# A change to a kernel

A Trainium2 kernel in raw Bass. Each change is traced through the code before it is run; then its result is given, and at the end why.

## The inputs

From the reference program:

~~~python
kernel_name = 'mk_gnn_resnorm_d2_gnn_r8_c708e9'
~~~

The reference program's inputs, by name, type and shape:

~~~text
x: float32 [12500, 128]
src: int32 [200000]
dst: int32 [200000]
edge_attr3_1x32: float32 [200000, 1, 32]
edge_type_5: int32 [200000]
edge_weight1: float32 [200000, 1]
L0_gnn_w1: float32 [640, 128]
L0_gnn_b1: float32 [640]
L0_gnn_g1: float32 [128]
L0_gnn_be1: float32 [128]
L0_gnn_w2: float32 [640, 128]
L0_gnn_b2: float32 [640]
L0_gnn_g2: float32 [128]
L0_gnn_be2: float32 [128]
L1_gnn_W_in: float32 [128, 128]
L1_gnn_Wf1: float32 [32, 128]
L1_gnn_bf1: float32 [128]
L1_gnn_Wf2: float32 [128, 128]
L1_gnn_bf2: float32 [128]
L1_gnn_Wo1: float32 [128, 128]
L1_gnn_bo1: float32 [128]
L1_gnn_Wo2: float32 [128, 128]
L1_gnn_bo2: float32 [128]
~~~

## The kernel

This version passes the check below. Parts that the changes do not touch are left out, as marked.

~~~python
import numpy as np
import concourse.bass as bass
from concourse import mybir
from contextlib import ExitStack
N, E, D, T, RBF = 12500, 200000, 128, 5, 32
EPS = 1e-5
P = 128
TD = T * D
WINDOW = 128
GROUP_TILES = 4
GROUP_EDGES = GROUP_TILES * P
HALF_TILES = 2 * GROUP_TILES
ITER_TILES = 2 * HALF_TILES
COLS_HALF = HALF_TILES * P
ITERS = -(-E // (ITER_TILES * P))
HALVES = 2 * ITERS + 2
TILES = ITERS * ITER_TILES
GATHER_SLOTS = 4
# ... lines 19 to 21 left out
COLS = TILES + GATHER_SLOTS * HALF_TILES
LAST_TILES = -(-E // P) - (TILES - HALF_TILES)
# ... lines 24 to 54 left out
CHUNKS_IN = CHUNKS - 1
CHUNK_ITERS = ITERS - CHUNKS_IN
RAW_ITERS = (5, 5)
RAW_TILES = max(RAW_ITERS) * ITER_TILES
RAW_TWICE = 2 * 16
TURNED = CHUNKS
RAW_BEFORE = (0, RAW_ITERS[0] * ITER_TILES)
FIRST_STEPS = BESIDE * STEP_SLOTS
STEP_STARTS = [(start - FIRST_ITERS) * STEP_SLOTS for start in PART_ENDS[:-1]] + [FIRST_STEPS]
STEPS = FIRST_STEPS + STEPS_IN[-1]
STEPS_KEPT = [end - start for start, end in zip(STEP_STARTS, STEP_STARTS[1:] + [STEPS])]
STEP_LOOPS = (STEPS_IN[-1] - 2) // STEP_SLOTS
STEP_COLS = STEPS + 7
FAR = 1.0e6
EXP_LN_SET = 6
CONSTANTS = 18
assert 0 < LAST_TILES <= GROUP_TILES
assert ITERS % 2 == 0 and all(end % 2 == 0 for end in PART_ENDS) and CHUNK_ITERS % 2 == 0
assert all(2 * n + 2 * n * ITER_TILES - RAW_TWICE + 6 <= 2 * CHUNK_ITERS for n in RAW_ITERS)
assert X_COLS * X_PARTS == N and X_COLS % BN_CHUNK == 0 and GROUPS % 4 == 0
assert all(kept >= n for kept, n in zip(STEPS_KEPT, STEPS_IN)) and FIRST_STEPS <= WIDE and TABLE_ITERS < FIRST_ITERS and HOT <= WIDE and 4 * LOOP4Y == OUT_SLOTS * LOOP8Y == CHUNKS - 1
def gnn_program(nc, dram, out):
    f32, bf16, i32, i16, u8 = mybir.dt.float32, mybir.dt.bfloat16, mybir.dt.int32, mybir.dt.int16, mybir.dt.uint8
    ALU, ACT, AX = mybir.AluOpType, mybir.ActivationFunctionType, mybir.AxisListType
    ds = bass.ds
    ctx = ExitStack()
    with ctx:
        def sb(name, shape, dt=f32):
            return ctx.enter_context(nc.sbuf_tensor(name, shape, dt))
        def pb(name, shape):
            return ctx.enter_context(nc.psum_tensor(name, shape, f32))
        def sem(name):
            return ctx.enter_context(nc.semaphore(name))
        table = [nc.dram_tensor(f"messages_{i}", (NPAD, TD), f32).ap() for i in range(2)]
        node_rows = nc.dram_tensor("node_rows", (NPAD, D), f32).ap()
        htable = nc.dram_tensor("h_in", (NBUF, D), f32).ap()
        x1_rows = nc.dram_tensor("x1_rows", (CHUNKS * P, WIDE), f32).ap()
        sorted_rows = nc.dram_tensor("sorted_rows", (TILES * P, ROW), f32).ap()
        dst_rows = nc.dram_tensor("dst_rows", (RANGE_PARTS + 1, 4 * GROUP_EDGES), i16).ap()
        base_dram = nc.dram_tensor("group_base", (RANGE_PARTS, 4), i32).ap()
        span_dram = nc.dram_tensor("group_span", (RANGE_PARTS, 4), i32).ap()
        buf_x = sb("buf_x", [P, NBUF])
        buf_a = sb("buf_a", [P, NBUF])
        src_idx = sb("src_idx", [P, COLS], i32)
        msg_idx = sb("msg_idx", [P, COLS], i32)
        dst_local = sb("dst_local", [P, COLS])
        cutoff = sb("cutoff", [P, COLS])
        base_row = sb("base_row", [1, GROUPS + 4], i32)
        base_bc = sb("base_bc", [P, GROUPS], i32)
        span_bc = sb("span_bc", [P, GROUPS], i32)
        flag_f = sb("flag_f", [P, 1])
        flag_i = sb("flag_i", [P, 1], i32)
        edge_rows = sb("edge_rows", [P, 2 * HALF_TILES * ROW])
        onehot = sb("onehot", [P, 2, HALF_TILES, WINDOW])
        work = sb("work", [P, 10 * WIDE])
        x_onehot = sb("x_onehot", [P, GROUP_TILES, WIDE])
        x_rem = sb("x_rem", [P, GROUP_TILES])
        h_stage = sb("h_stage", [P, 2, P])
        ones_d = sb("ones_d", [P, P])
        iota_f = sb("iota_f", [P, WIDE])
        part_i = sb("part_i", [P, 1], i32)
        part_f = sb("part_f", [P, 1])
        w_types = [sb(f"w_types_{i}", [P, TD]) for i in range(2)]
        b_types = [sb(f"b_types_{i}", [P, TD]) for i in range(2)]
        gamma = [sb(f"gamma_{i}", [P, 1]) for i in range(2)]
        beta = [sb(f"beta_{i}", [P, 1]) for i in range(2)]
        w_in = sb("w_in", [P, D])
        ident = sb("ident", [P, P])
        wf1 = sb("wf1", [2 * RBF, D])
        bf1 = sb("bf1", [P, 1])
        bf1_below = sb("bf1_below", [P, 1])
        wf2 = sb("wf2", [P, D])
        bias, filter_bias = (sb(name, [1, D]) for name in ("bias", "filter_bias"))
        bias_parts, filter_parts = (sb(name, [1, 3, D], bf16) for name in ("bias_parts", "filter_parts"))
        bias_rows, filter_rows = (sb(name, [3, D], bf16) for name in ("bias_rows", "filter_rows"))
        ones_rows = sb("ones_rows", [3, P], bf16)
        cut_stage = sb("cut_stage", [P, 2, HALF_TILES])
        wo1 = sb("wo1", [P, D])
        bo1 = sb("bo1", [P, 1])
        wo2 = sb("wo2", [P, D])
        src_high = sb("src_high", [P, COLS], bf16)
        earlier = sb("earlier", [P, P], bf16)
        ones_b = sb("ones_b", [P, P], bf16)
        first_place = sb("first_place", [P, PARTS, HOT])
        block_end = sb("block_end", [P, PARTS])
        block_end_i = sb("block_end_i", [P, 1], i32)
        beyond_blocks = sb("beyond_blocks", [P, 1])
        bn_mv = sb("bn_mv", [P, 2])
        bn_scale = sb("bn_scale", [P, 1])
        bn_shift = sb("bn_shift", [P, 1])
        bn_tmp = sb("bn_tmp", [P, 2])
        eps_col = sb("eps_col", [P, 1])
        zero_col = sb("zero_col", [P, 1])
        half_col = sb("half_col", [P, 1])
        bn_cols = [first_place[:, 0, 0:N // BN_CHUNK * 6], work[:, 0:N // BN_CHUNK * 6]]
        bn_raw = [c.rearrange("p (c s) -> p c s", s=6) for c in bn_cols]
        ln_cols = msg_idx[:, 0:OUT_SLOTS * 40].bitcast(f32)
        ln_raw = ln_cols[:, 0:OUT_SLOTS * 24].rearrange("p (c s) -> p c s", s=6)
        ln_mv = ln_cols[:, OUT_SLOTS * 24:OUT_SLOTS * 32].rearrange("p (c s) -> p c s", s=2)
        ln_log, ln_rstd = (ln_cols[:, OUT_SLOTS * (32 + 4 * i):OUT_SLOTS * (36 + 4 * i)] for i in range(2))
        half_cols = HALF_TILES * D
        gathered = [[c.rearrange("p (t n) -> p t n", t=HALF_TILES) for c in (
            edge_rows[:, 0:half_cols], edge_rows[:, half_cols:2 * half_cols],
            spare[:, at:at + half_cols], spare[:, at + half_cols:at + 2 * half_cols])]
            for spare, at in ((buf_x, RAW_ITERS[0] * ITER_TILES * P), (buf_a, RAW_ITERS[1] * ITER_TILES * P or 3 * WIDE))]
        raw_rows = [c[:, 0:RAW_TILES * P].rearrange("p (t n) -> p t n", n=P) for c in (buf_x, buf_a)]
        row_stages = [buf_a[:, i * WIDE:(i + 1) * WIDE] for i in range(6, CHUNKS)] + [
            x_onehot[:, 2, :], x_onehot[:, 3, :], work[:, 8 * WIDE:9 * WIDE], work[:, 9 * WIDE:10 * WIDE],
            edge_rows[:, 3 * WIDE + P:4 * WIDE + P], onehot[:, :, :, :].rearrange("p h t n -> p (h t n)")[:, COLS:COLS + 2 * P]]
        y_row_stage = buf_x[:, (CHUNKS - 1) * WIDE:CHUNKS * WIDE]
        masks_apart = GROUPS // T
        raw_masks = [c.rearrange("p (n t) -> p n t", t=T) for c in (
            span_bc[:, 0:masks_apart * T].bitcast(f32),
            cut_stage[:, :, :].rearrange("p h t -> p (h t)")[:, 0:(RAW_TILES - masks_apart) * T])]
        raw_type = x_onehot[:, 1, P:P + RAW_TILES]
        raw_picked = work[:, 2320 + TD:2320 + 2 * TD].rearrange("p (t d) -> p t d", t=T)
        raw_hot = work[:, WIDE:WIDE + COLS_HALF].rearrange("p (t n) -> p t n", n=WINDOW)
        msg_halves = [c[:, h * HALF_TILES * ROW:(h + 1) * HALF_TILES * ROW].rearrange("p (t n) -> p t n", t=HALF_TILES)
                      for c in (edge_rows, buf_a[:, MSG_COLS:MSG_COLS + 2 * HALF_TILES * ROW]) for h in range(2)]
        out_rows = work[:, 0:SLOTS * TD].rearrange("p (q n) -> p q n", q=SLOTS)
        stage5 = work[:, :].rearrange("p (a j n) -> p a j n", a=5, j=2)
        abs_z, relu_z, log_z, soft = (stage5[:, a] for a in range(4))
        soft_halves = [stage5[:, 3], stage5[:, 2]]
        high_hot = work[:, SLOTS * TD:SLOTS * TD + 2 * HOT].bitcast(bf16).rearrange("p (h j n) -> p h j n", h=2, j=2)
        picked = work[:, 3 * WIDE:3 * WIDE + 2 * HOT].rearrange("p (j n) -> p j n", j=2)
        lane_counts = first_place[:, 1:PARTS, :].rearrange("p a n -> p (a n)").bitcast(bf16)[:, 0:PARTS * HOT].rearrange(
            "p (i n) -> p i n", i=PARTS)
        place_stage = work[:, SLOTS * TD + 3 * HOT:SLOTS * TD + 3 * HOT + 2 * HALF_TILES].rearrange("p (h t) -> p h t", h=2)
        x1_stage = buf_a[:, 2 * WIDE:3 * WIDE]
        rows_in = buf_a[:, 2 * WIDE:2 * WIDE + STEP_SLOTS * GROUP_TILES * ROW].rearrange("p (q t n) -> p q t n", q=STEP_SLOTS, t=GROUP_TILES)
        x_in, squares, centred = (work[:, i * WIDE:(i + 1) * WIDE] for i in range(3))
        square_sum, sd, rstd = (buf_a[:, NPAD + 8 * i:NPAD + 4 + 8 * i] for i in range(3))
        h_rows = buf_a[:, 8 * WIDE:9 * WIDE]
        y_rows = [c[:, i * WIDE:(i + 1) * WIDE] for c in (edge_rows, onehot[:, :, :, :].rearrange("p h t n -> p (h t n)"))
                  for i in range(4)]
        dst_bc = buf_a[:, 0:COLS_HALF].bitcast(i16).rearrange("p (h n) -> p h n", h=2)
        h_win = buf_a[:, 7168:7680].rearrange("p (h j n) -> p h j n", h=2, j=2)
        x_dst = buf_a[:, 7680:8192]
        x_h = buf_a[:, 5632:5632 + P]
        places = msg_idx
        f_sb = buf_a[0:2 * RBF, 16 * WIDE:16 * WIDE + 2 * GROUP_EDGES].rearrange("p (h n) -> p h n", h=2)
        spread = onehot[:, :, :, :].rearrange("p h t n -> p h (t n)")
        step_hot = [work[:, i * WIDE:(i + 1) * WIDE].rearrange("p (t n) -> p t n", t=GROUP_TILES) for i in (2, 3, 8, 9)]
        window_at = dst_local[:, 0:STEP_COLS]
        step_group = dst_local[0:1, STEP_COLS:2 * STEP_COLS].bitcast(i32)
        step_column = src_high[0:1, 0:2 * STEP_COLS].bitcast(i32)
        x1_in = buf_a[:, 12 * WIDE:16 * WIDE].rearrange("p (q n) -> p q n", q=4)
        spare_hots = [x_onehot[:, 2 * i:2 * i + 2, :].rearrange("p a (t n) -> p (a t) n", n=WINDOW) for i in range(2)]
        hots = [onehot[:, 0], onehot[:, 1]] + spare_hots
        dst_groups = buf_a[0:RANGE_PARTS, 0:4 * GROUP_EDGES].bitcast(i32).rearrange("p (g n) -> p g n", g=4)
        dst_short = buf_a[0:RANGE_PARTS, 4 * GROUP_EDGES:6 * GROUP_EDGES].bitcast(i16)
        dst_tiles = onehot[:, :, :, :].rearrange("p h t n -> p (h t n)")[:, 0:COLS].bitcast(i32)
        src_split = onehot[:, :, :, :].rearrange("p h t n -> p (h t n)")[:, 0:COLS].bitcast(i32)
        type_tiles = edge_rows[:, 0:COLS].bitcast(i32)
        block_counts = [x_onehot[:, i, 0:HOT] for i in range(2)] + [onehot[:, :, :, :].rearrange("p h t n -> p (h t n)")[:, 0:HOT]]
        block_ends, end_column = x_onehot[:, 2, 0:HOT], x_onehot[:, 3, 0:HIGH]
        step_reached = x_onehot[:, 3, HIGH:HIGH + (STEPS + 2) // 2].bitcast(bf16)
        iota_i = x_onehot[:, 0, :].bitcast(i32)
        range_f = x_onehot[0:RANGE_PARTS, 1, 0:8].rearrange("p (a g) -> p a g", a=2)
        range_i = x_onehot[0:RANGE_PARTS, 1, 8:16].bitcast(i32).rearrange("p (a g) -> p a g", a=2)
        off_f = x_onehot[0:RANGE_PARTS, 1, 16:24].rearrange("p (a g) -> p a g", a=2)
        limits = x_onehot[0:RANGE_PARTS, 1, 24:27]
        banks = pb("banks", [P, 8 * WIDE])
        ps_a = [banks[:, 2 * i * WIDE:2 * (i + 1) * WIDE] for i in range(3)]
        ps_b = [banks[:, (4 + i) * WIDE:(5 + i) * WIDE] for i in range(4)]
        ps_z = [ps_a[0][:, j * WIDE:(j + 1) * WIDE] for j in range(2)]
        ps_w = [ps_a[1][:, j * WIDE:(j + 1) * WIDE] for j in range(2)]
        sum_banks = 2 * (ps_b[3], ps_a[0][:, WIDE:2 * WIDE])
        ps_sums = [[bank[:, j * WINDOW:(j + 1) * WINDOW] for j in range(2)] for bank in sum_banks]
        lanes = ps_a[2][:, 0:2 * HOT].rearrange("p (j n) -> p j n", j=2)
        ps_extra = ps_b[2]
        ps_node_rows = ps_w
        ps_raw, ps_raw_turned = ps_a[1][:, 0:TD], ps_a[0][:, 0:P]
        raw_biased = ps_raw.rearrange("p (t d) -> p t d", t=T)
        ps_raw_sums = [ps_b[2][:, (2 + j) * WINDOW:(3 + j) * WINDOW] for j in range(2)]
        ps_counts = [bank[:, 0:HOT] for bank in ps_b[2:4] + [ps_a[0][:, WIDE:2 * WIDE]]]
        ps_before = [bank[:, 0:HOT] for bank in ps_b[0:2] + [ps_a[0][:, 0:WIDE]]]
        ps_steps = [ps_b[2][:, start:start + n] for start, n in zip(STEP_STARTS[:-1], STEPS_KEPT)] + [ps_b[3][:, 0:STEPS_KEPT[-1]]]
        ps_seg = [ps_b[2][:, 0:P], ps_b[0][:, 0:P], ps_b[1][:, 0:P], ps_w[1][:, 0:P], ps_w[0][:, 0:P]]
        beside_bank = [0, 1, 2, 0]
        ps_h, ps_c = ps_b[0:2], ps_b[2:4]
        ps_mean, ps_hrows, ps_xrows = ps_w[0], ps_w[1], ps_b[2]
        ps_iota = ps_a[2][:, 2 * HOT:2 * HOT + WINDOW]
        ps_step_iota = ps_b[3][:, WIDE - P:WIDE]
        ps_part = ps_b[3][:, WIDE - P - 1:WIDE - P]
        ps_bias = ps_b[2][0:1, 0:D]
        s_range_in, s_edges_in, s_const_in = sem("range_in"), sem("edges_in"), sem("const_in")
        s_x_in = [sem(f"x_in_{i}") for i in range(X_PARTS)]
        s_iota, s_setup = sem("iota_made"), sem("setup_step")
        s_range_out, s_range_back = sem("range_and_short_rows_stored"), sem("range_back")
        s_parts_in, s_bias_split, s_bias_passed = sem("bias_rows_in"), sem("bias_split"), sem("first_bias_through_second_filter")
        s_bn, s_bn_sd = [sem(f"bn_step_{i}") for i in range(2)], sem("bn_sd")
        s_h_ready = [sem(f"h_ready_{i}") for i in range(2)]
        s_mm_done = [sem(f"transform_done_{i}") for i in range(2)]
        s_row_ready = [sem(f"rows_ready_{i}") for i in range(2)]
        s_row_out = [sem(f"rows_out_{q}") for q in range(SLOTS)]
        s_clear = sem("acc_cleared")
        s_gather = [[sem(f"gathered_{h}_{j}") for j in range(2)] for h in range(GATHER_SLOTS)]
        s_onehot = [sem(f"onehot_ready_{i}") for i in range(2)]
        s_agg = [sem(f"agg_ready_{i}") for i in range(2)]
# ... lines 255 to 294 left out
        AHEAD = 3
        def scattered(uses):
            return uses * (16 * HALF_TILES)
        RANGE_LINKS = 14
        def rows_out(rnd, q, stores=None):
            each = len(range(q, BLOCKS, SLOTS))
            return ((each if stores is None else stores) + (1 + rnd * each)) * 16
        def first_turn(p, slot):
            return (2 * RAW_ITERS[p] - slot + GATHER_SLOTS - 1) // GATHER_SLOTS
        def gathers(p, slot, j, turn):
            missing = 0 if slot < GATHER_SLOTS - 1 else GROUP_TILES - LAST_TILES if j == 0 else GROUP_TILES
            done = (turn + (1 - first_turn(p, slot))) * GROUP_TILES - (missing if isinstance(turn, int) and turn == PAIRS - 1 else 0)
            return (done + p * ((PAIRS - first_turn(0, slot)) * GROUP_TILES - missing)) * 16
# ... lines 308 to 312 left out
        def raw_half(p, k):
            t = raw_tile(p, k)
            return t // HALF_TILES if t is not None and t % HALF_TILES == HALF_TILES - 1 else None
# ... lines 316 to 322 left out
        def _(sp):
# ... lines 324 to 364 left out
            def load_attributes(h, half):
                sp.dma_start(f_sb[:, h, :], dram["attr"][ds(half * (2 * RBF), 2 * RBF), :]).then_inc(s_f_in[h], 16)
            def load_ends(h, half):
                sp.dma_start(dst_bc[:, h, :], dst_flat[0:1, ds(half * COLS_HALF, COLS_HALF)].broadcast_to([P, COLS_HALF])
# ... lines 369 to 392 left out
            def load_windows(h, bases):
                for j in range(2):
                    sp.dma_start(h_win[:, h, j, :], htable[ds(bases[j], WINDOW), :]).then_inc(s_win_in[h], 16)
            def load_bases(r):
                return nc.values_load_multi_w_load_instructions(
                    base_row[0:1, ds(r * 4, 4)], engines=[mybir.EngineType.SP], min_val=0, max_val=N - WINDOW,
                    skip_runtime_bounds_check_because="computed as a minimum with N - WINDOW")[1]
            bases = load_bases(0)
            flag = nc.sync.value_load(flag_i[0:1, 0:1], min_val=0, max_val=1)
            def first_windows():
                for h in range(2):
                    load_windows(h, bases[2 * h:2 * h + 2])
# ... lines 405 to 419 left out
            def refill(beyond):
                def refill_step(r, adding, last_turn=False, opening=False):
                    bases = load_bases(r + 1)
                    for h in range(2):
# ... lines 424 to 438 left out
                        load_windows(h, bases[2 * h:2 * h + 2])
# ... lines 440 to 500 left out
        def _(pool):
            nc.gpsimd.iota(iota_i, [[1, WIDE]], base=0, channel_multiplier=0).then_inc(s_iota, 1)
            nc.gpsimd.iota(part_i[:, :], [[0, 1]], base=0, channel_multiplier=1).then_inc(s_iota, 1)
            def gather_pass(p, source, last_wait):
                for s, v in last_wait:
                    pool.wait_ge(s, v)
                for half in range(2 * RAW_ITERS[p], 2 * ITERS):
                    h = half % GATHER_SLOTS
                    if half >= 2 * RAW_ITERS[p] + GATHER_SLOTS:
                        pool.wait_ge(s_agg[p], half + (1 - 2 * RAW_ITERS[p] - GATHER_SLOTS))
                    for t in range(LAST_TILES if half == 2 * ITERS - 1 else HALF_TILES):
                        nc.gpsimd.indirect_dma_start(
                            gathered[p][h][:, t, :], None, source,
                            bass.IndirectOffsetOnAxis(ap=msg_idx[:, half * HALF_TILES + t:half * HALF_TILES + t + 1], axis=0),
# ... lines 515 to 557 left out
            def scatter_rows(r, u):
                for h in range(2):
                    pool.wait_ge(s_tagged, r * 2 + (h + 1))
                    for j in range(2):
                        pool.wait_ge(s_msg, r * 4 + (2 * h + j + 1 + SLOT2))
                        for t in range(j * GROUP_TILES, (j + 1) * GROUP_TILES):
                            column = r * ITER_TILES + h * HALF_TILES + t
# ... lines 565 to 587 left out
        def _(act):
# ... lines 589 to 653 left out
            def convolution_step(r):
                for h in range(2):
                    k, slot = r * 2 + h, r % 2 * 2 + h
                    act.wait_ge(s_cut, k + 4)
                    if r >= 2:
                        act.wait_ge(s_scat[slot], scattered(r // 2))
                    for j in range(2):
                        act.wait_ge(s_hexp, k * 2 + (j + 1))
                        for t in range(GROUP_TILES):
                            i = j * GROUP_TILES + t
                            last = nc.scalar.activation(msg_halves[slot][:, i, 0:D], ps_h[j][:, t * D:(t + 1) * D], ACT.Copy,
# ... lines 665 to 707 left out
        def _(dve):
            chain_sem, chain_at = None, 0
            def begin_chain(s, at=0):
                nonlocal chain_sem, chain_at
                chain_sem, chain_at = s, at
# ... lines 713 to 725 left out
            link(nc.vector.tensor_scalar(range_i[:, 0, :], range_f[:, 0, :], float(N - WINDOW), None, ALU.min))
            link(nc.vector.tensor_tensor(range_f[:, 1, :], range_f[:, 1, :], range_i[:, 0, :], ALU.subtract))
            link(nc.vector.tensor_copy(limits[:, 2:3], part_i[0:RANGE_PARTS, :]))
            link(nc.vector.tensor_scalar(limits[:, 0:1], limits[:, 2:3], float(WIDE), float(-WIDE * (CHUNK_ITERS - 1)),
                                         ALU.mult, ALU.add))
            link(nc.vector.tensor_scalar(limits[:, 1:2], limits[:, 2:3], float(N), float((CHUNKS_IN - 1) * WIDE - WINDOW),
# ... lines 732 to 737 left out
            def set_up():
# ... lines 739 to 754 left out
                link(nc.vector.tensor_scalar(flag_i[:, :], flag_f[:, :], float(WINDOW), None, ALU.is_ge))
# ... lines 756 to 806 left out
            def build_onehot(p, half, slot):
                shape = [P, HALF_TILES, WINDOW]
                nc.vector.tensor_tensor(
                    hots[slot], ps_iota.unsqueeze(1).broadcast_to(shape),
                    dst_local[:, ds(half * HALF_TILES, HALF_TILES)].unsqueeze(2).broadcast_to(shape),
                    ALU.is_equal).then_inc(s_onehot[p], 1)
            def build_high(p, it, h):
                shape = [P, HALF_TILES, HIGH]
                nc.vector.tensor_tensor(
                    high_hot[:, h, :, :].rearrange("p j (t n) -> p (j t) n", t=GROUP_TILES),
                    ps_iota[:, 0:HIGH].unsqueeze(1).broadcast_to(shape),
                    src_high[:, ds(it * ITER_TILES + h * HALF_TILES, HALF_TILES)].unsqueeze(2).broadcast_to(shape),
# ... lines 819 to 845 left out
            def keep_places(it, h, k):
                dve.wait_ge(s_placed, k + (1 + SLOT2))
                nc.vector.tensor_copy(places[:, ds(it * ITER_TILES + h * HALF_TILES, HALF_TILES)], place_stage[:, h, :]
# ... lines 849 to 883 left out
            def step_table():
                begin_chain(s_table)
                dve.wait_ge(s_steps, PARTS)
                for i, (n, first) in enumerate(zip(STEPS_KEPT, STEP_STARTS)):
                    at, group = window_at[:, first:first + n], step_group[0:1, first:first + n]
                    link(nc.vector.tensor_scalar(at, ps_steps[i], float(P), float(NPAD - P), ALU.mult, ALU.min))
                    link(nc.vector.tensor_copy(step_column[0:1, first:first + n], at[0:1, :]))
# ... lines 891 to 898 left out
            def accumulate(p, acc, r, h, j, bases, slot):
                g = (r - RAW_ITERS[p]) * 4 + (2 * h + j)
                dve.wait_ge(s_agg[p], (r - RAW_ITERS[p]) * 2 + (h + 1))
                dve.wait_ge(s_acc[p], g + SUMS)
                at = acc[:, ds(bases[2 * h + j], WINDOW)]
                nc.vector.tensor_tensor(at, at, ps_sums[slot][j], ALU.add).then_inc(s_acc[p], 1)
            def beyond_window(p, acc, r, h):
                for j in range(2):
# ... lines 907 to 914 left out
                    nc.vector.scalar_tensor_tensor(out=x_rem[:, :], in0=cols, scalar=float(WINDOW),
# ... lines 916 to 918 left out
                    with dve.Fori(0, WIDE_STEPS) as b:
# ... lines 920 to 928 left out
                        at = acc[:, ds(b * WIDE, WIDE)]
                        nc.vector.tensor_tensor(at, at, ps_extra[:, :], ALU.add)
                    nc.vector.drain()
            def load_bases(r):
                return nc.values_load_multi_w_load_instructions(
                    base_row[0:1, ds(r * 4, 4)], engines=[mybir.EngineType.DVE], min_val=0, max_val=N - WINDOW,
                    skip_runtime_bounds_check_because="computed as a minimum with N - WINDOW")[1]
# ... lines 936 to 976 left out
            def ranked_with(p, k):
                raw = 2 * RAW_ITERS[p]
                n = k - raw
                first = n + min(n // HALF_TILES, raw)
                return range(first, first + 1 + (n % HALF_TILES == HALF_TILES - 1 and n // HALF_TILES < raw))
            def bias_raw(p, t):
                n = RAW_BEFORE[p] + t
                dve.wait_ge(s_raw_mm, n + 1)
                if n:
                    dve.wait_ge(s_raw_picked, n)
                nc.vector.tensor_tensor(raw_biased, raw_biased,
                                        b_types[p][:, :].rearrange("p (t d) -> p t d", t=T), ALU.add).then_inc(s_raw_biased, 1)
            def pick_raw(p, t):
                n = RAW_BEFORE[p] + t
                dve.wait_ge(s_raw_biased, n + 1)
                if n:
                    dve.wait_ge(s_raw_rows, n)
                mask = raw_masks[t >= masks_apart][:, t % masks_apart, :]
                nc.vector.tensor_tensor(raw_picked, raw_biased, mask.unsqueeze(2).broadcast_to([P, T, D]),
                                        ALU.mult).then_inc(s_raw_picked, 1)
            def message_raw(p, t):
                dve.wait_ge(s_raw_picked, RAW_BEFORE[p] + t + 1)
                nc.vector.tensor_reduce(raw_rows[p][:, t, :], raw_picked.rearrange("p t d -> p d t"), AX.X, ALU.add
                                        ).then_inc(s_raw_rows, 1)
            def onehot_raw(p, half):
                n = RAW_BEFORE[p] // HALF_TILES + half
                if n:
                    dve.wait_ge(s_raw_agg, n)
                shape = [P, HALF_TILES, WINDOW]
                nc.vector.tensor_tensor(
                    raw_hot, ps_iota.unsqueeze(1).broadcast_to(shape),
                    dst_local[:, half * HALF_TILES:(half + 1) * HALF_TILES].unsqueeze(2).broadcast_to(shape),
                    ALU.is_equal).then_inc(s_raw_hot, 1)
            def accumulate_raw(p, acc, half, added):
                bases = nc.values_load_multi_w_load_instructions(
                    base_row[0:1, 2 * half:2 * half + 2], engines=[mybir.EngineType.DVE], min_val=0, max_val=N - WINDOW,
                    skip_runtime_bounds_check_because="computed as a minimum with N - WINDOW")[1]
                dve.wait_ge(s_acc[p], added + SUMS)
                n = RAW_BEFORE[p] // HALF_TILES + half
                dve.wait_ge(s_raw_agg, n + 1)
                for j in range(2):
                    if n or j:
                        dve.wait_ge(s_raw_acc, 2 * n + j)
                    at = acc[:, ds(bases[j], WINDOW)]
                    nc.vector.tensor_tensor(at, at, ps_raw_sums[j], ALU.add).then_inc(s_raw_acc, 1)
                dve.wait_ge(s_raw_acc, 2 * n + 2)
            def raw_beyond(p, acc):
                for half in range(2 * RAW_ITERS[p]):
                    for t in range(half * HALF_TILES, (half + 1) * HALF_TILES):
                        bias_raw(p, t)
                        pick_raw(p, t)
                        message_raw(p, t)
                    onehot_raw(p, half)
                    rank_half(p, half // 2, half % 2, 0)
                    accumulate_raw(p, acc, half, 0)
# ... lines 1032 to 1037 stand in the diff
                if beyond:
                    ranked = ()
                    build_onehot(p, k + 1, 1 - h)
                    rank_half(p, r, h, i)
                else:
                    ranked = ranked_with(p, k)
                    if k + AHEAD < 2 * ITERS:
                        build_onehot(p, k + AHEAD, (2 * u + h + AHEAD) % 4)
                    if t is not None:
                        bias_raw(p, t)
                    if raw_half(p, k - 2) is not None:
                        onehot_raw(p, raw_half(p, k - 2))
                    if p == 1 and k == 2 * ITERS - 1:
                        accumulate(p, acc, r, h, 0, bases, 2 * u + h)
                        last_y()
                    for m in ranked:
                        if p == 1 and m // 2 in PART_STARTS[1:] and m % 2 == 0:
                            load_lanes(PART_STARTS.index(m // 2))
                        rank_half(p, m // 2, m % 2, part_of(m // 2))
                        if p == 1 and m != ranked[-1]:
                            keep_places(m // 2, m % 2, m)
                    if t is not None:
                        pick_raw(p, t)
                closing = isinstance(r, int) and r == ITERS - 1 and h == 1
# ... lines 1062 to 1069 stand in the diff
                else:
# ... lines 1071 to 1077 stand in the diff
                whole = end // 2 - (end == ITERS)
                for r in range(first, first + first % 2):
                    bases = load_bases(r)
                    for h in range(2):
                        round_half(p, acc, r, r % 2, h, i, bases, beyond)
                for r2 in turns(dve, (first + 1) // 2, whole, beyond):
                    for u in range(2):
                        r = r2 * 2 + u
                        bases = load_bases(r)
                        for h in range(2):
                            round_half(p, acc, r, u, h, i, bases, beyond)
                for r in range(2 * whole, end):
                    bases = load_bases(r)
                    for h in range(2):
                        round_half(p, acc, r, r % 2, h, i, bases, beyond)
            def hots_ahead(p):
                for half in range(2 * RAW_ITERS[p], 2 * RAW_ITERS[p] + AHEAD):
                    build_onehot(p, half, half % GATHER_SLOTS)
            def count_beyond():
                build_onehot(0, 2 * RAW_ITERS[0], 0)
                raw_beyond(0, buf_a)
                for i in range(PARTS):
                    round_loop(0, buf_a, max(RAW_ITERS[0], PART_STARTS[i]), PART_ENDS[i], i, True)
                dve.wait_ge(s_acc[0], GROUPS - 1 - 4 * RAW_ITERS[0] + SUMS)
                with dve.Fori(0, CHUNKS_IN) as c:
                    node_stats(1, buf_a, c)
            def count_round():
                hots_ahead(0)
                round_loop(0, buf_a, RAW_ITERS[0], CHUNK_ITERS, None, False)
                for r2 in turns(dve, CHUNK_ITERS // 2, PAIRS):
                    for u in range(2):
                        r = r2 * 2 + u
                        bases = load_bases(r)
                        dve.wait_ge(s_acc[0], (r - RAW_ITERS[0]) * 4 + SUMS)
                        node_stats(1, buf_a, r - CHUNK_ITERS)
                        for h in range(2):
                            round_half(0, buf_a, r, u, h, None, bases, False)
            def rank_beyond():
                build_onehot(1, 2 * RAW_ITERS[1], 0)
                raw_beyond(1, buf_x)
                for i in range(PARTS):
                    if i:
                        load_lanes(i)
                    round_loop(1, buf_x, max(RAW_ITERS[1], PART_STARTS[i]), PART_ENDS[i], i, True)
                dve.wait_ge(s_acc[1], GROUPS - 1 - 4 * RAW_ITERS[1] + SUMS)
                y_chunk(0)
                centre(0)
                with dve.Fori(1, CHUNKS_IN) as m:
                    scale_rows(m - 1)
                    y_chunk(m)
                    centre(m)
                last_y()
            def chunk_step(r, u, first):
                m = r - CHUNK_ITERS
                bases = load_bases(r)
                if not first:
                    scale_rows(m - 1)
                dve.wait_ge(s_acc[1], (r - RAW_ITERS[1]) * 4 + SUMS)
                y_chunk(m)
                round_half(1, buf_x, r, u, 0, None, bases, False)
                centre(m)
                round_half(1, buf_x, r, u, 1, None, bases, False)
            def rank_round():
                hots_ahead(1)
                round_loop(1, buf_x, RAW_ITERS[1], CHUNK_ITERS, None, False)
                for u in range(2):
                    chunk_step(CHUNK_ITERS + u, u, u == 0)
                for r2 in turns(dve, CHUNK_ITERS // 2 + 1, PAIRS):
                    for u in range(2):
                        chunk_step(r2 * 2 + u, u, False)
            def round_pass(p):
                dve.wait_ge(s_clear, 2 * p + 2)
                dve.wait_ge(s_row_ready[p], BLOCKS + SLOT3)
                nc.vector.tensor_copy(ps_iota, iota_f[:, 0:WINDOW]).then_inc(s_ps_iota, 1)
# ... lines 1152 to 1187 left out
            def stage_cutoff(it, h):
                nc.vector.tensor_copy(cut_stage[:, h, :],
                                      cutoff[:, ds(it * ITER_TILES + h * HALF_TILES, HALF_TILES)]).then_inc(s_cut, 1)
            def spread_beyond(r, h):
                with dve.Fori(0, 2) as j:
# ... lines 1193 to 1199 left out
                    nc.vector.scalar_tensor_tensor(out=x_dst, in0=dst, scalar=float(WINDOW), in1=x_onehot[:, 0, :],
# ... lines 1201 to 1224 left out
            def add_segment(k, q, column, bank):
                dve.wait_ge(s_seg, k + (1 + STEP_SLOTS))
                dve.wait_ge(s_added, k + SLOT2)
                at = buf_x[:, ds(column, P)]
                nc.vector.tensor_tensor(at, at, ps_seg[bank], ALU.add).then_inc(s_added, 1)
            def convolution_step(r, u, uses, beyond, adding=False):
                for h in range(2):
# ... lines 1232 to 1247 left out
                    if uses is not None or k:
# ... lines 1249 to 1252 left out
                    if uses is not None:
                        dve.wait_ge(s_scat[2 * u + h], scattered(uses))
                    nc.vector.tensor_copy(messages[:, :, D],
                                          src_idx[:, ds(r * ITER_TILES + h * HALF_TILES, HALF_TILES)]).then_inc(s_tagged, 1)
# ... lines 1257 to 1276 left out
            for c in (edge_rows, buf_a[:, MSG_COLS:MSG_COLS + 2 * HALF_TILES * ROW]):
# ... lines 1278 to 1363 left out
        def _(pe):
# ... lines 1365 to 1405 left out
                for n in range(TRANS_ITERS * SLOTS, BLOCKS):
                    transform_block(n, n)
            def turn_raw(p, t):
                n = RAW_BEFORE[p] + t
                pe.wait_ge(s_raw_in, 16 * (RAW_BEFORE[p] + RAW_ITERS[p] * ITER_TILES))
                if n:
                    pe.wait_ge(s_raw_h, n)
                nc.tensor.transpose(ps_raw_turned, raw_rows[p][:, t, :], ident[:, :]).then_inc(s_raw_turned, 1)
            def transform_raw(p, t):
                n = RAW_BEFORE[p] + t
                pe.wait_ge(s_raw_h, n + 1)
                if n:
                    pe.wait_ge(s_raw_picked, n)
                nc.tensor.matmul(ps_raw[:, 0:WIDE], h_stage[:, t % 2, :], w_types[p][:, 0:WIDE], start=True, stop=True)
                nc.tensor.matmul(ps_raw[:, WIDE:TD], h_stage[:, t % 2, :], w_types[p][:, WIDE:TD],
                                 start=True, stop=True).then_inc(s_raw_mm, 1)
            def sum_raw(p, half):
                n = RAW_BEFORE[p] // HALF_TILES + half
                pe.wait_ge(s_raw_rows, (n + 1) * HALF_TILES)
                pe.wait_ge(s_raw_hot, n + 1)
                if n:
                    pe.wait_ge(s_raw_acc, 2 * n)
                for j in range(2):
                    for t in range(GROUP_TILES):
                        last = nc.tensor.matmul(ps_raw_sums[j], raw_rows[p][:, half * HALF_TILES + j * GROUP_TILES + t, :],
                                                raw_hot[:, j * GROUP_TILES + t, :], start=(t == 0), stop=(t == GROUP_TILES - 1))
                last.then_inc(s_raw_agg, 1)
            def sum_beyond(p, rows_of, k):
                for j in range(2):
                    with pe.Fori(0, WIDE_STEPS) as b:
                        rows = rows_of(j)
                        pe.wait_ge(s_xoh[p], (k * 2 + j) * WIDE_STEPS + b + 1)
                        for t in range(GROUP_TILES):
                            last = nc.tensor.matmul(ps_extra[:, :], rows[:, t, :], x_onehot[:, t, :],
                                                    start=(t == 0), stop=(t == GROUP_TILES - 1))
                        last.then_inc(s_xagg[p], 1)
            def raw_beyond(p):
                pe.wait_ge(s_row_ready[p], BLOCKS + SLOT3)
                for half in range(2 * RAW_ITERS[p]):
                    for t in range(half * HALF_TILES, (half + 1) * HALF_TILES):
                        turn_raw(p, t)
                        transform_raw(p, t)
                    sum_raw(p, half)
                    sum_beyond(p, lambda j: raw_rows[p][:, half * HALF_TILES + j * GROUP_TILES:half * HALF_TILES + (j + 1) * GROUP_TILES, :],
                               half)
            def aggregate(p, r2, u, h, beyond, between=None):
                r = r2 * 2 + u
                raw = None if beyond else raw_tile(p, r * 2 + h)
                closing = isinstance(r2, int) and r2 == PAIRS - 1 and 2 * u + h == GATHER_SLOTS - 1
                slot = 2 * u + h
                rows_in_slot = gathered[p][slot]
                hot = hots[h if beyond else slot]
                def rows_in(j):
                    if j and closing:
                        return rows_in_slot[:, GROUP_TILES:HALF_TILES, :]
                    pe.wait_ge(s_gather[slot][j], gathers(p, slot, j, r2))
                    return rows_in_slot[:, j * GROUP_TILES:(j + 1) * GROUP_TILES, :]
                if beyond:
                    sum_beyond(p, rows_in, r * 2 + h)
                for j in range(2):
                    if j and between:
                        between()
                    if j and closing:
                        continue
                    rows_in_group = rows_in(j)
                    if j == 0:
                        pe.wait_ge(s_onehot[p], r2 * 4 + (2 * u + h + 1 - 2 * RAW_ITERS[p]))
                        pe.wait_ge(s_acc[p], r2 * 8 + (4 * u + 2 * h - 4 * RAW_ITERS[p] + 6))
                    tiles = LAST_TILES if closing else GROUP_TILES
                    for t in range(tiles):
                        last = nc.tensor.matmul(ps_sums[slot][j], rows_in_group[:, t, :], hot[:, j * GROUP_TILES + t, :],
                                                start=(t == 0), stop=(t == tiles - 1))
                last.then_inc(s_agg[p], 1)
                if not beyond:
                    if raw_tile(p, r * 2 + h - 1) is not None:
                        transform_raw(p, raw_tile(p, r * 2 + h - 1))
                    if raw is not None:
                        turn_raw(p, raw)
                    if raw_half(p, r * 2 + h - 3) is not None:
                        sum_raw(p, raw_half(p, r * 2 + h - 3))
            def mean(m):
                pe.wait_ge(s_y, m + 1)
                pe.wait_ge(s_yc, m + SLOT2)
                nc.tensor.matmul(ps_mean, ones_d[:, :], buf_x[:, ds(m * WIDE, WIDE)], start=True, stop=True
                                 ).then_inc(s_mean, 1)
            def rows(m):
                pe.wait_ge(s_yc, m + (1 + SLOT2))
                pe.wait_ge(s_hrow, m + SLOT2)
                pe.wait_ge(s_x1, m + SLOT2)
                for b in range(4):
                    tile = slice(b * P, (b + 1) * P)
                    nc.tensor.matmul(ps_hrows[:, tile], centred[:, tile], w_in[:, :], start=True, stop=True)
                    last = nc.tensor.matmul(ps_xrows[:, tile], centred[:, tile], ident[:, :], start=True, stop=True)
                last.then_inc(s_rows, 1)
            def round_loop(p, first, end, beyond):
                whole = end // 2 - (end == ITERS)
                for r in range(first, first + first % 2):
                    for h in range(2):
                        aggregate(p, r // 2, r % 2, h, beyond)
                for r2 in turns(pe, (first + 1) // 2, whole, beyond):
                    for u in range(2):
                        for h in range(2):
                            aggregate(p, r2, u, h, beyond)
# ... lines 1509 to 1512 left out
            def count_round(beyond):
# ... lines 1514 to 1517 left out
                else:
                    round_loop(0, RAW_ITERS[0], CHUNK_ITERS, False)
                    for r in range(CHUNK_ITERS, ITERS):
                        aggregate(0, r // 2, r % 2, 0, False)
                        pe.wait_ge(s_acc[0], (r - RAW_ITERS[0]) * 4 + SUMS)
                        turn_nodes(TURNED + r - CHUNK_ITERS, r - CHUNK_ITERS, buf_a)
# ... lines 1524 to 1540 left out
            def rank_round():
                round_loop(1, RAW_ITERS[1], CHUNK_ITERS, False)
                for r2 in turns(pe, CHUNK_ITERS // 2, PAIRS):
                    for u in range(2):
                        aggregate(1, r2, u, 0, False, lambda: mean(r2 * 2 + (u - CHUNK_ITERS)))
                        aggregate(1, r2, u, 1, False, lambda: rows(r2 * 2 + (u - CHUNK_ITERS)))
# ... lines 1547 to 1576 left out
            def sum_segment(k, q, bank, added=None):
                pe.wait_ge(s_step_hot, k + 1)
                if added is not None:
# ... lines 1580 to 1712 left out
~~~

## The check

Each version is built for the chip and then run in the instruction-level simulator with its race detector on. The run must end, and the outputs must be finite and agree with the reference within bounds. A version can fail by a data race, a semaphore race, a deadlock, NaN or inf, wrong values, a read of memory that it has not written, or a refusal by the build. The simulator fills memory that was never written with NaN and refuses most reads of bytes that still belong to an earlier tile.

## Change 1, to the kernel above

~~~diff
--- before.py
+++ after.py
@@ -1032,6 +1032,7 @@
                     beyond_window(p, acc, half // 2, half % 2)
                     if p == 1:
                         keep_places(half // 2, half % 2, half)
+            unsummed = {}
             def round_half(p, acc, r, u, h, i, bases, beyond):
                 k = r * 2 + h
                 t = None if beyond else raw_tile(p, k - 2)
@@ -1062,8 +1063,13 @@
                 summed = closing and p == 1 and not beyond
                 if beyond:
                     beyond_window(p, acc, r, h)
-                for j in range(0 if summed else 1 if closing else 2):
-                    accumulate(p, acc, r, h, j, bases, 2 * u + h)
+                late = not beyond and k < 2 * CHUNK_ITERS - 1
+                for at in (unsummed.pop(p, None), None if late else (r, h, bases, 2 * u + h)):
+                    if at is not None:
+                        for j in range(0 if summed else 1 if closing else 2):
+                            accumulate(p, acc, at[0], at[1], j, at[2], at[3])
+                if late:
+                    unsummed[p] = (r, h, bases, 2 * u + h)
                 if beyond:
                     if p == 1:
                         keep_places(r, h, k)
@@ -1071,7 +1077,7 @@
                     if t is not None:
                         message_raw(p, t)
                     if raw_half(p, k - 4) is not None:
-                        accumulate_raw(p, acc, raw_half(p, k - 4), (k + 1 - 2 * RAW_ITERS[p]) * 2)
+                        accumulate_raw(p, acc, raw_half(p, k - 4), (k + (not late) - 2 * RAW_ITERS[p]) * 2)
                     if p == 1:
                         keep_places(ranked[-1] // 2, ranked[-1] % 2, ranked[-1])
             def round_loop(p, acc, first, end, i, beyond):
~~~

### Trace

1. The diff, in order.
 - Hunk 1 adds the Python dict `unsummed`, keyed by pass.
 - Hunk 2 delays `accumulate` by one half while `late` holds. It touches `ps_sums`, `acc`, `s_agg`, `s_acc` and the base values.
 - Hunk 3 changes the `added` count in `accumulate_raw` from `(k + 1 - 2 * RAW_ITERS[p]) * 2` to `(k + (not late) - 2 * RAW_ITERS[p]) * 2`, which feeds the `s_acc` wait.

2. Bounds. ITERS = ceil(200000 / 2048) = 98 and RAW_ITERS = (5, 5), so the first summed half is k = 10. Let n = k - 10. With `late`, n = 0 sums nothing, and n = 1 sums half 0. In the middle, n sums n-1. At k = 2 * CHUNK_ITERS - 1 the pop gives the previous half and the tuple gives the current one, so both are summed. Later halves are immediate. `closing` is k = 195, far past the delay, so its shorter j range meets only its own half. No half is lost and none is summed twice.

3. Count inside `accumulate`. It receives `at[0]` and `at[1]`, so g = 2(n-1) + j for the delayed half, and `dve.wait_ge(s_acc[p], g + SUMS)` counts exactly the earlier additions. The `s_agg` wait is n for half n-1, which is the right half. The slot travels in the tuple too.

4. Count inside `accumulate_raw`. While late, halves 0 to n-1 have been added at that point: 2n additions, matching `added` = 2n. At the flush, `added` is 2(n+1), matching both sums. This count closes.

5. Can the engines block each other? The PE waits for `s_acc` at 2n + 6 before half n. SUMS is in a left-out line. The alternating pair in `sum_banks` needs half n-2 to be added before half n writes, which fits SUMS = 8: 8 + 2(n-1) = 2n + 6. DVE at round n wants half n-1, which the PE can produce once n-3 is added; round n-2 supplied it. The raw path also fits: `bias_raw` at round k wants the transform issued after aggregate k-1, whose accumulator need was met by round k-1. No cycle appears in the printed waits.

6. Are the PSUM banks still protected? Half n+1 uses the bank of n-1, and the PE's wait is on the actual additions through `s_acc`. A later addition simply holds the PE longer. The bank reuse is safe with that count.

7. The removed early wait on `s_agg` had a neighbour: what else relied on it? At round k, DVE issues `build_onehot(p, k + AHEAD, (2 * u + h + AHEAD) % 4)` first. With AHEAD = 3 the slot is (k+3) % 4 = (k-1) % 4, so it overwrites `hots` of half k-1. `build_onehot` contains no wait. Before the change, round k-1 ended with `accumulate` of half k-1, whose `dve.wait_ge(s_agg[p], ...)` proved the PE had finished reading that slot. Now round k-1 waits only for half k-2.

8. First trips in pass 0. `hots_ahead(0)` fills halves 10, 11 and 12 in slots 2, 3 and 0, since it uses `half % GATHER_SLOTS`. Round k = 10 (u = 0, because r = 5 passes `r % 2` = 1; so the slot is 2 * 1 + 0 + 3 = 5 % 4 = 1) builds half 13 into slot 1. That slot is new. It then sums nothing. Round k = 11 builds half 14 into slot (2 + 1 + 3) % 4 = 2, the slot the PE reads in `hot[:, j * GROUP_TILES + t, :]` for half 10. Step 8's parenthesis on u is only r % 2 = 1, consistent with k % 4. DVE has not waited for `s_agg[0]` at all, and the PE may still be waiting for `s_gather`.

9. Could another wait stand in? `bias_raw` at round k-1 waits for the transform of `raw_tile(p, k - 3)`, issued after aggregate k-2, so it proves only half k-2. `accumulate_raw` at round k-1 waits for a `sum_raw` also issued after aggregate k-2. `onehot_raw` waits for an earlier raw sum. The matching `bias_raw` of round k, which would prove half k-1, comes after the build. `rank_half` is left out; the printed `aggregate` signals only through `s_agg` and the raw work, with no ranking matmul whose completion it could await. The PE's `s_onehot` wait guards a build before its read, never an overwrite after it.

10. Middle trip k = 40: DVE overwrites slot 39 % 4 = 3 having proved only half 38. The gap repeats every late round. After the flush the immediate sums close it again. The Trainium skill's overview says engines run in parallel and order only through semaphores, so nothing else separates this SBUF write from the PE read.

11. The delayed base values are kept from the preceding `load_bases`. Their register lifetime depends on unseen builder work, so no fault is claimed there.

12. Ranking: the unordered DVE write of `onehot`/`x_onehot` against the PE read appears first, at half 14's build over half 10's matrix. Wrong sums could follow, but the race detector is expected to report the missing order first. The forecast is a data race.

Verdict before the run: it fails with a data race (chance of passing: 5 in 100).

### Result

The version failed with a data race.

~~~text
RaceCondition: Single-core race (core 0)
WRITE(x_onehot) without proper synchronization with prior op READ(x_onehot) which is PE instruction #296, but this WRITE is only synchronized with PE instructions through #295.
Prior Instruction I-72425 :  PE Matmult wait:S[acc_done_0]>=6 out=[dt.float32@banks_set+3584:[[4096, 128], [1, 128]]] in=[dt.float32@x_onehot_set:[[2048, 128], [1, 128]], dt.float32@buf_x_set+10240:[[12800, 128], [1, 128]]] start_tensor_calc=True stop_tensor_calc=False tile_size=(128, 128) tile_position=(0, 0) 
Current Instruction I-37245 : DVE TensorTensor out=[dt.float32@x_onehot_set:[[2048, 128], [1, 1024]]] in=[dt.float32@banks_set+2832:[[4096, 128], [0, 8], [1, 128]], dt.float32@dst_local_set+112:[[1600, 128], [1, 8], [0, 128]]] op=AluOpType.is_equal  update:S[onehot_ready_0]++1
~~~

## Trying a fix

Step 8 found this fault. The message's `dst_local` offset 112 is half 14, written to slot 2, `x_onehot`, while PE Matmult #296, waiting `acc_done_0` >= 6, still reads half 10's matrix there. The build must follow an `s_agg` wait covering half k-1; the delayed `accumulate` already has it.

~~~diff
--- before.py
+++ after.py
@@ -1043,6 +1043,4 @@
                 else:
                     ranked = ranked_with(p, k)
-                    if k + AHEAD < 2 * ITERS:
-                        build_onehot(p, k + AHEAD, (2 * u + h + AHEAD) % 4)
                     if t is not None:
                         bias_raw(p, t)
@@ -1071,4 +1069,6 @@
                 if late:
                     unsummed[p] = (r, h, bases, 2 * u + h)
+                if not beyond and k + AHEAD < 2 * ITERS:
+                    build_onehot(p, k + AHEAD, (2 * u + h + AHEAD) % 4)
                 if beyond:
                     if p == 1:
~~~

In round k the build now follows the `accumulate` of half k-1, whose `s_agg` wait covers every PE read of that slot. Build order and `s_onehot` counts stay the same. The PE needs only matrices up to half k by then, built by round k-3, so no cycle appears. Remaining risks are the base values kept across `load_bases`, and left-out ranking code that may have leaned on the earlier order or wait; both look smaller than the closed gap. Chance of passing: 77 in 100.

The patched version failed with a data race.

~~~text
RaceCondition: Single-core race (core 0)
WRITE(msg_idx) without proper synchronization with prior op READ(msg_idx) that updates gathered_0_0 to 4176, but this WRITE only waited on gathered_0_0 >= 4160.
Prior Instruction I-18523 :  PL DMACopy out=[dt.float32@edge_rows_set:[[2304, 128], [1, 128]]] in=[dt.float32@messages_1_set:[[128, 62720], [1, 128]], dt.int32@msg_idx_set+704:[[1600, 128], [1, 1]], R[Pool_last_index_18521]] queue=qPoolDynamic mode=Copy oob_is_err=True cce_op=AluOpType.bypass single_packet=False ant_dge_precooked=False  update:S[gathered_0_0]+=16
Current Instruction I-50914 : DVE TensorCopy wait:S[places_staged]>=91 out=[dt.int32@msg_idx_set+704:[[1600, 128], [1, 8]]] in=[dt.float32@work_set+5016:[[5120, 128], [1, 8]]]  update:S[places_kept]++1
~~~

### A second try, on top of the first

The first fault is gone; another that it hid now shows. In pass 1, `keep_places` writes `msg_idx` from column 704, half 88, while a Pool gather raising `gathered_0_0` to 4176 still reads it; DVE has proved only 4160. At k = 89, n = 79, so `ranked_with` gives 88 and 89, and 88 is kept before any `accumulate`. Round 88 has summed only half 87. The line `late = not beyond and k < 2 * CHUNK_ITERS - 1` set this off. From n = 80 the kept half is k itself, never yet proved. The repair must prove half 88 in round 88 and each later half in its own round. Ending pass 1's delay there supplies both; postponing the keeps would disturb left-out ranking waits. Before that, kept halves trail safely.

~~~diff
--- before.py
+++ after.py
@@ -1062,5 +1062,5 @@
                 if beyond:
                     beyond_window(p, acc, r, h)
-                late = not beyond and k < 2 * CHUNK_ITERS - 1
+                late = not beyond and k < (2 * RAW_ITERS[1] * (HALF_TILES + 1) - 2 if p else 2 * CHUNK_ITERS - 1)
                 for at in (unsummed.pop(p, None), None if late else (r, h, bases, 2 * u + h)):
                     if at is not None:
~~~

The pass 1 bound is 10 * 9 - 2 = 88, so round 88 sums halves 87 and 88, and every later round sums its own half before keeping it. The early keep of 88 in round 89 is then covered. `accumulate_raw` follows `late`, so its count stays right, and the build still follows the sums. What remains is the base values held over `load_bases`, which could give wrong sums, and unseen ordering in left-out lines. Chance of passing: 82 in 100.

The patched version passed the check.

The run confirms both orderings and finds no further fault; the patched version was not run on a chip. It cures both faults but gives up pass 1's delay from half 88, and in immediate rounds the moved build waits for half k where k - 1 would do. "never yet proved" is false once `late` ends at 2 * CHUNK_ITERS - 1. "must prove half 88 in round 88" is too strong: an `s_agg` wait before the keep would do. "would disturb left-out ranking waits" was a guess.

## Why change 1 failed

Two reuses leaned on one wait. The `s_agg` wait in `accumulate`, at the end of each half's own round, proved that PE had finished with the one-hot slot and, since PE had waited for that half's gathers, that the gathers had finished reading their `msg_idx` columns. Delayed by a half, it came after `build_onehot` in the next round, and in pass 1 after the keeps that had caught up with the sums.

The rule for the matrix is that a build three halves ahead over four slots needs half k - 1 proved. The rule for `keep_places` is that the gathers of the kept half, where it has any, must be proved finished before its columns are written.

Both rules follow from the code and the messages. The Trainium skill's architecture overview makes unsynchronised concurrent access a real hazard, so a chip could multiply by half 14's mask or gather with a place as its row index; neither was run on a chip.

The trace in hindsight. Steps 7 and 8 decided the first fault: the overwritten slot is (k - 1) % 4, and the delayed `s_agg` wait was its guard. Recounting turns up a slip: step 8 opens round 10 with "u = 0", but r = 5 passes `r % 2` = 1, so u is 1 and h is 0. Its slot arithmetic already uses 1, so slots 1 and 2 stand. Step 7 asked what else relied on the wait but followed only the matrices; it missed `keep_places`, whose overwrite of `msg_idx` in pass 1 surfaced in the first try's run. Step 5 inferred SUMS = 8 with its line left out; step 9 leaned on the unprinted `rank_half` and `raw_tile`. The first message settles step 9's doubt for that pair: no other wait covered the read. The patched version passes the check with the delay kept in pass 0 and in pass 1 up to half 87, which agrees with steps 3 to 6 and shows no fault from the kept base values of step 11. The middle trip of step 10 was not tested with the fault in place. Its "every late round" is off by one at both ends: round 10 is late but takes a slot that is new to the pass, as step 8 says, while round 147, where `late` is already false, still builds before the sums, with only half 145 proved.

To carry over. When a consumer's wait is moved one round later, list every buffer whose reuse relied on that wait, not only the one it names, including index columns that an earlier stage of the same chain reads. Compare each reuse distance, in every pass and up to its last rounds, with the last half the writing engine has proved finished.
